# A change to a kernel

A Trainium2 kernel in raw Bass. Each change is traced through the code before it is run; then its result is given, and at the end why.

## The inputs

From the reference program:

~~~python
kernel_name = 'mk_prb_d1_jaxref_r4_38bd3c'
_drawn_inputs = setup_inputs
def setup_inputs(seed: int=0):
    np.random.seed(seed)
    _w = jnp.asarray
    def _L0_attn_setup():
        import jax, jax.numpy as jnp
        import numpy as np
        K_FACTOR = 0.5
        key = jax.random.key(seed)
        k1, k2, k3, k4 = jax.random.split(key, 4)
        B, S, H, I = (1, 512, 1024, 2752)
        x = jax.random.normal(k1, (B, S, H), dtype=jnp.float32)
        w_gate = jax.random.normal(k2, (I, H), dtype=jnp.float32) * 0.02
        w_up = jax.random.normal(k3, (I, H), dtype=jnp.float32) * 0.02
        w_down = jax.random.normal(k4, (H, I), dtype=jnp.float32) * 0.02
        return {'x': x, 'w_gate': w_gate, 'w_up': w_up, 'w_down': w_down}
    _L0_attn_in = _L0_attn_setup()
    def _L0_ffn_setup():
        import jax, jax.numpy as jnp
        import numpy as np
        HID, INT, LAT, NE, K = (1024, 2048, 512, 8, 2)
        LN_EPS = 1e-05
        def _layernorm(x, gamma, beta):
            mu = jnp.mean(x, axis=-1, keepdims=True)
            var = jnp.var(x, axis=-1, keepdims=True)
            return (x - mu) * jax.lax.rsqrt(var + LN_EPS) * gamma + beta
        key = jax.random.key(seed)
        ks = jax.random.split(key, 8)
        s = lambda d: 1.0 / np.sqrt(d)
        return {'hidden_states': jax.random.normal(ks[0], (4, 512, HID), jnp.float32), 'gate_w': jax.random.normal(ks[1], (HID, NE), jnp.float32) * s(HID), 'up_w': jax.random.normal(ks[2], (HID, INT), jnp.float32) * s(HID), 'down_w': jax.random.normal(ks[3], (INT, HID), jnp.float32) * s(INT), 'fc1_w': jax.random.normal(ks[4], (HID, LAT), jnp.float32) * s(HID), 'fc2_w': jax.random.normal(ks[5], (LAT, HID), jnp.float32) * s(LAT), 'expert_w': jax.random.normal(ks[6], (LAT, LAT), jnp.float32), 'ln_gamma': jnp.ones((HID,), jnp.float32), 'ln_beta': jnp.zeros((HID,), jnp.float32)}
    _L0_ffn_in = _L0_ffn_setup()
    _d = {'L0_attn_x': _L0_attn_in['x'], 'L0_attn_w_gate': _L0_attn_in['w_gate'], 'L0_attn_w_up': _L0_attn_in['w_up'], 'L0_attn_w_down': _L0_attn_in['w_down'], 'L0_ffn_gate_w': _L0_ffn_in['gate_w'], 'L0_ffn_up_w': _L0_ffn_in['up_w'], 'L0_ffn_down_w': _L0_ffn_in['down_w'], 'L0_ffn_fc1_w': _L0_ffn_in['fc1_w'], 'L0_ffn_fc2_w': _L0_ffn_in['fc2_w'], 'L0_ffn_expert_w': _L0_ffn_in['expert_w'], 'L0_ffn_ln_gamma': _L0_ffn_in['ln_gamma'], 'L0_ffn_ln_beta': _L0_ffn_in['ln_beta']}
    _x0 = _d['L0_attn_x']
    _d['L0_attn_x'] = jax.random.normal(jax.random.fold_in(jax.random.key(seed), 1), (4, 512, 1024), dtype=_x0.dtype)
    del _x0
    return _d
def setup_inputs(seed=0):
    import zlib
    import numpy as np
    out = dict(_drawn_inputs(seed))
    spreads = {'L0_ffn_ln_gamma': (1.0, 0.2), 'L0_ffn_ln_beta': (0.0, 0.1)}
    factors = {}
    for name, (base, spread) in spreads.items():
        noise = np.random.default_rng([zlib.crc32(name.encode()), seed]).standard_normal(out[name].shape)
        drawn = base * np.exp(spread * noise) if base else spread * noise
        out[name] = jnp.asarray(drawn.astype(out[name].dtype))
    for name, factor in factors.items():
        out[name] = (out[name] * factor).astype(out[name].dtype)
    return out
~~~

## The kernel

This version passes the check below. Parts that the changes do not touch are left out, as marked.

~~~python
from contextlib import ExitStack
import numpy as np
import concourse.bass as bass
from concourse import mybir
F32 = mybir.dt.float32
F32R = mybir.dt.float32r
I32 = mybir.dt.int32
U8 = mybir.dt.uint8
BF16 = mybir.dt.bfloat16
I16 = mybir.dt.int16
ALU = mybir.AluOpType
ACT = mybir.ActivationFunctionType
AX = mybir.AxisListType
P = 128
N = 512
TOKENS, HID = 2048, 1024
GATED, SHARED, LATENT, EXPERTS = 2752, 2048, 512, 8
KEPT = GATED - GATED // 2
EPS = 1e-5
TILES = N // P
BLOCKS = TOKENS // N
HK = HID // P
LK = LATENT // P
GK = -(-GATED // P)
# ... lines 25 to 39 stand in the diff
for _s, (_name, _n) in enumerate(STEPS):
    START[_name], END[_name], SET[_name] = _m, _m + _n - 1, _s % 2
    _m += _n
GRANULES = _m
ENDS = sorted(END.values())
# ... lines 45 to 50 stand in the diff
    FILLED[key] = len(FILLED)
# ... lines 52 to 61 stand in the diff
for _t in range(TILES):
    _fill(("out", 0, _t), _t)
for _t in range(TILES):
    for _h in range(2):
        _fill(("token", _t, _h), 2 * (_t % 2) + _h)
# ... lines 67 to 74 stand in the diff
    bank, use = USE[key]
# ... lines 76 to 102 stand in the diff
            return ctx.enter_context(nc.sbuf_tensor(name, shape, dt))
        def over(name, shape, dt, offset):
            return nc.alloc_sbuf_tensor_at(name, shape, dt, offset=offset)
# ... lines 106 to 122 stand in the diff
        positive = sb("positive", [P, GK, TILES, P], U8)
        rows = sb("rows", [P, 2, HID], F32)
        relu2 = rows[:, :, :].rearrange("p a (b n) -> p (a b) n", n=N)
        gamma_all = sb("gamma_all", [P, HID], F32)
        beta_all = sb("beta_all", [P, HID], F32)
        ident = sb("ident", [P, P], F32)
        junk_v = sb("junk_v", [P, GK, P], U8)
        junk_s = sb("junk_s", [P, GK, P], BF16)
# ... lines 131 to 140 left out
        top = sb("top", [P, TILES, 8], F32)
# ... lines 142 to 147 left out
        banks = [ctx.enter_context(nc.psum_tensor(f"bank{i}", [P, N], F32)) for i in range(8)]
        raw_loaded = [sem(f"raw_loaded{i}") for i in range(RING)]
# ... lines 150 to 152 left out
        hi_ready = sem("hi_ready")
        lo_ready = sem("lo_ready")
        granule_used = sem("granule_used")
        bank_filled = sem("bank_filled")
        bank_emptied = [sem(f"bank_emptied{i}") for i in range(8)]
        operand_hi = sem("operand_hi")
        hidden_lo = sem("hidden_lo")
        silu_done = sem("silu_done")
        signs_done = sem("signs_done")
        mag_ready = sem("mag_ready")
        route_ready = sem("route_ready")
# ... lines 164 to 169 stand in the diff
        prod_ready = sem("prod_ready")
        norm_step = sem("norm_step")
        std_ready = sem("std_ready")
        apply_step = sem("apply_step")
        tokens_ready = sem("tokens_ready")
        stored = sem("stored")
        def source(m):
# ... lines 177 to 193 stand in the diff
            n = P if k < GK - 1 else LAST
            return w_down[k * P:k * P + n, i * N:(i + 1) * N], n, N
        def rows_of(t):
            return rows[:, t % 2, :]
        block = ctx.enter_context(nc.Block())
        @block.sync
# ... lines 200 to 218 stand in the diff
                    load_granule(m + RING)
                    for t in range(TILES):
                        if m == RESIDUAL_LOAD[t]:
                            if t < 2:
                                sp.wait_ge(hidden_lo, (b + 1) * SC * TILES + 1)
                            else:
                                sp.wait_ge(apply_step, b * 4 * TILES + 4 * (t - 1))
                            load_rows(b, t)
                        if m == TOKENS_LOAD[t]:
                            if t < 2:
                                sp.wait_ge(apply_step, b * 4 * TILES + 4 * (t + 3))
# ... lines 230 to 232 left out
                for t in range(TILES):
                    bank, value = emptied(b, ("out", 1, t))
# ... lines 235 to 240 left out
            sp.wait_ge(stored, 16 * (TILES * BLOCKS + 1))
        @block.gpsimd
        def _(pool):
            pool.memset(ident[:, :], 0.0).then_inc(ident_ready, 1)
# ... lines 245 to 274 stand in the diff
                act.activation(std[:, t:t + 1], var[:, t:t + 1], ACT.Sqrt).then_inc(std_ready, 1)
            def count(b, k, n, t):
# ... lines 277 to 281 left out
            def turn_tokens(t, fills):
                for h in range(2):
                    act.wait_ge(bank_filled, fills[h])
                    half = HK // 2
                    act.activation(tok[0][:, h * half:(h + 1) * half, t * P:(t + 1) * P],
                                   banks[2 * (t % 2) + h][:, :].rearrange("p (k n) -> p k n", n=P),
                                   ACT.Copy).then_inc(operand_hi, 1)
            def read_step(b, name):
                kind, i = name
# ... lines 291 to 297 stand in the diff
                        act.wait_ge(bank_filled, filled(b, (*name, t)))
                        if i < GC - 1:
                            act.activation(mag[:, 4 * i:4 * i + 4, t, :],
                                           banks[bank][:, :].rearrange("p (k n) -> p k n", n=P),
                                           ACT.Silu).then_inc(bank_emptied[bank], 1)
                        else:
# ... lines 304 to 313 stand in the diff
                        act.wait_ge(bank_filled, filled(b, (*name, t)))
                        act.activation(relu2[:, t, :], banks[bank][:, :], ACT.Relu).then_inc(bank_emptied[bank], 1)
                        act.wait_ge(bank_emptied[bank], emptied(b, (*name, t))[1])
                        act.activation(hidden[0][:, i % 2 * TILES + t, :], relu2[:, t, :],
                                       ACT.Square).then_inc(operand_hi, 1)
                    if kind == "routed":
                        act.wait_ge(bank_filled, filled(b, (*name, t)))
# ... lines 321 to 332 stand in the diff
                        if m - n in SEARCH_AT:
                            count(b, SEARCH_AT[m - n], n, t)
                    for t in range(TILES):
                        if m == NORM_AT[t]:
                            standard(TILES + 8 * b + t, t)
                        if m == TOKENS_AT[t]:
# ... lines 339 to 349 stand in the diff
                pe.matmul(out, left[0], right[0], start=first, stop=False)
                pe.matmul(out, left[0], right[1], start=False, stop=False)
                return pe.matmul(out, left[1], right[0], start=False, stop=last)
            def wait_bank(b, key):
                bank, value = emptied(b, key)
                pe.wait_ge(bank_emptied[bank], value - 1)
            def turn_token(t):
                for h in range(2):
                    for k in range(HK // 2):
                        last = pe.transpose(banks[2 * (t % 2) + h][:, k * P:(k + 1) * P],
# ... lines 360 to 370 stand in the diff
                m = START[name] + k
                _, n, width = source(m)
                r = m % RING
                pe.wait_ge(lo_ready, b * GRANULES + m + 1)
# ... lines 375 to 385 stand in the diff
                if kind == "out" and i == 0:
                    bank, value = emptied(b, ("turn", 0, k))
                    pe.wait_ge(bank_emptied[bank], value)
                right = [part[0:n, r, 0:width] for part in w]
                for t in range(TILES):
# ... lines 391 to 394 left out
                    if kind in ("gate", "up"):
                        last = product(out[:, 0:width], [p[:, k, s] for p in tok], right, k == 0, k == count - 1)
# ... lines 397 to 407 stand in the diff
                if k < count - 1:
                    last.then_inc(granule_used, 1)
            for s in bank_emptied:
# ... lines 411 to 429 stand in the diff
                            t = TURN_AFTER.index(k)
                            pe.wait_ge(tokens_ready, TILES * (b + 1) + t + 1)
# ... lines 432 to 435 left out
        def _(dve):
# ... lines 437 to 448 left out
            def normalise(e, t, loads):
                dve.wait_ge(rows_loaded[t % 2], 16 * loads)
                moments(e, t, rows_of(t))
                inverse(e, t)
                dve.tensor_scalar(rows_of(t), rows_of(t), mv[:, t, 0:1], rstd[:, t:t + 1], ALU.subtract,
                                  ALU.mult).then_inc(tokens_ready, 1)
            def turn_tokens(t, highs):
                for h in range(2):
                    half = HK // 2
                    bank = 2 * (t % 2) + h
                    s = slice(t * P, (t + 1) * P)
                    dve.wait_ge(operand_hi, highs + h + 1)
# ... lines 461 to 471 stand in the diff
                        bank, value = emptied(b, ("gate", c, t))
                        dve.wait_ge(bank_emptied[bank], value)
# ... lines 474 to 477 left out
                for i, (ks, ns) in enumerate(parts):
                    dve.tensor_scalar(positive[:, ks, :, ns], mag[:, ks, :, ns], 0.0, 2.0, ALU.is_ge,
                                      ALU.mult).then_inc(signs_done, 1)
                    dve.wait_ge(signs_done, b * (GC + 1) + c + i + 1)
                    bits = mag[:, ks, :, ns].bitcast(I32)
                    dve.tensor_scalar(bits, bits, 0x7FFFFFFF, None, ALU.bitwise_and).then_inc(mag_ready, 1)
# ... lines 484 to 493 stand in the diff
                if kind == "gate":
                    read_gate(b, i)
# ... lines 496 to 509 stand in the diff
                        over_bank, over_value = emptied(b, ("routed" if i < 2 else "shared", i % 2, t))
                        dve.wait_ge(bank_emptied[over_bank], over_value)
                        dve.tensor_tensor(acc[:, t, cols], banks[bank][:, :], acc[:, t, cols],
# ... lines 513 to 543 stand in the diff
                dve.wait_ge(search, at)
                dve.scalar_tensor_tensor(out=step[:, :], in0=cnt[:, :], scalar=float(PAD + 1), in1=cand[:, :],
                                         op0=ALU.is_le, op1=ALU.mult).then_inc(search, 1)
# ... lines 547 to 558 left out
            def drop_ties(b):
# ... lines 560 to 574 left out
                with dve.If(excess > 0):
# ... lines 576 to 591 left out
                    for t in range(TILES):
# ... lines 593 to 598 left out
                                                 op0=ALU.is_le, op1=ALU.mult)
                        dve.drain()
# ... lines 601 to 619 stand in the diff
                    dve.wait_ge(bank_filled, filled(b, ("out", i, t)))
# ... lines 621 to 623 left out
            def apply_norm(b, t):
                at = (b * TILES + t) * 4
# ... lines 626 to 633 left out
                dve.tensor_tensor(acc[:, t, :], acc[:, t, :], rows_of(t), ALU.add).then_inc(apply_step, 1)
            dve.sem_inc(norm_step, 1)
# ... lines 636 to 644 stand in the diff
                    if m in READ_AT:
                        read_step(b, READ_AT[m])
# ... lines 647 to 653 stand in the diff
                            settle(b, SEARCH_AT[m] - 1)
                        search_bit(b, SEARCH_AT[m])
# ... lines 656 to 663 stand in the diff
                                bank, value = emptied(b, ("shared", i, t))
                                dve.wait_ge(bank_emptied[bank], value)
# ... lines 666 to 669 left out
                        if m == TOKENS_AT[t]:
# ... lines 671 to 680 stand in the diff
                    if m == OUT1 + RING:
                        add_out(b, 0)
                add_out(b, 1)
def kernel(**inputs):
    import concourse.bacc as bacc
    from concourse.bass_utils import run_bass_kernel_spmd
# ... lines 687 to 702 stand in the diff
~~~

## The check

Each version is built for the chip and then run in the instruction-level simulator with its race detector on. The run must end, and the outputs must be finite and agree with the reference within bounds. A version can fail by a data race, a semaphore race, a deadlock, NaN or inf, wrong values, a read of memory that it has not written, or a refusal by the build. The simulator fills memory that was never written with NaN and refuses most reads of bytes that still belong to an earlier tile.

## Change 1, to the kernel above

~~~diff
--- before.py
+++ after.py
@@ -25,15 +25,15 @@
 LAST = GATED - (GK - 1) * P
 PAD = P - LAST
 GC = -(-GATED // N)
-GATE_TAIL = GATED - (GC - 1) * N
+TAIL = GATED - (GC - 1) * N
 SC = SHARED // N
 RING = 4
 BITS = 31
 STEPS = [(("gate", c), HK) for c in range(GC)]
-STEPS += [(("latent", 0), HK), (("hidden", 0), HK), (("expert", 0), LK), (("hidden", 1), HK),
+STEPS += [(("latent", 0), HK), (("hidden", 0), HK), (("hidden", 1), HK),
           (("routed", 0), LK), (("routed", 1), LK), (("shared", 0), HK), (("shared", 1), HK),
           (("hidden", 2), HK), (("hidden", 3), HK), (("shared", 2), HK), (("shared", 3), HK)]
-STEPS += [(("up", c), HK) for c in range(GC)]
+STEPS += [(("up", c), HK) for c in range(GC - 1)]
 STEPS += [(("out", 0), GK), (("out", 1), GK)]
 START, END, SET = {}, {}, {}
 _m = 0
@@ -45,6 +45,7 @@
 INNER = GRANULES - len(STEPS)
 TURN_AFTER = [5, 9, 13, 17]
 AHEAD = 4
+TURN_LEAD = 5
 FILLED, USE = {}, {}
 USES = [0] * 8
 def _fill(key, bank):
@@ -52,10 +53,11 @@
     USE[key] = (bank, USES[bank])
     USES[bank] += 1
 for _name, _n in STEPS[:-2]:
+    if _name == ("up", GC - 2):
+        for _c in range(AHEAD):
+            _fill(("turn", 0, _c), _c)
     for _t in range(TILES):
         _fill((*_name, _t), 4 * SET[_name] + _t)
-for _c in range(AHEAD):
-    _fill(("turn", 0, _c), 4 + _c % 4)
 for _k in range(GK):
     if _k + AHEAD < GK:
         _fill(("turn", 0, _k + AHEAD), 4 + (_k + AHEAD) % 4)
@@ -67,8 +69,13 @@
 for _t in range(TILES):
     _fill(("out", 1, _t), 4 + _t)
 FILLS = len(FILLED)
-FIRST_FILLS = 2 * TILES
-FIRST_USES = [2, 2, 2, 2, 0, 0, 0, 0]
+FIRST = [("token", 0), ("token", 1), ("weights", 0), ("token", 2), ("token", 3), ("weights", 1)]
+FIRST_AT, _m = {}, 0
+for _key in FIRST:
+    FIRST_AT[_key] = _m
+    _m += 2 if _key[0] == "token" else LK
+FIRST_FILLS = _m
+FIRST_USES = [2, 2, 2, 2, 2, 2, 2, 2]
 def filled(b, key):
     return FIRST_FILLS + b * FILLS + FILLED[key] + 1
 def emptied(b, key):
@@ -76,27 +83,52 @@
     return bank, 1 + FIRST_USES[bank] + b * USES[bank] + use + 1
 def released(b, m):
     return RING + b * INNER + sum(1 for x in range(m + 1) if x not in ENDS)
+UP0, OUT0, OUT1 = START[("up", 0)], START[("out", 0)], START[("out", 1)]
+HIGH_FROM = {"latent": 0, "hidden": LK, "turn": LK + SC * TILES, "token": LK + SC * TILES + GK}
+HIGHS = LK + SC * TILES + GK + 2 * TILES
+def highs(b, kind, n):
+    return 2 * TILES + b * HIGHS + HIGH_FROM[kind] + n
 READ_AT = {END[name] + RING: name for name, _ in STEPS if name[0] not in ("up", "out")}
-READ_UP_AT = {END[("up", c)] + (RING if c < GC - 1 else 1): ("up", c) for c in range(GC)}
-SEARCH_FROM = END[("gate", GC - 1)] + RING + 1
-UP0, OUT0, OUT1 = START[("up", 0)], START[("out", 0)], START[("out", 1)]
-SEARCH_AT = {SEARCH_FROM: 0}
+READ_UP_AT = {END[("up", c)] + (RING if c < GC - 2 else 1): ("up", c) for c in range(GC - 1)}
+SEARCH_AT = {END[("gate", GC - 1)] + RING + 1: 0}
 while len(SEARCH_AT) < BITS:
-    SEARCH_AT[max(SEARCH_AT) + (4 if max(SEARCH_AT) < UP0 else 3)] = len(SEARCH_AT)
-SEARCH_END = max(SEARCH_AT) + 3
-PRODUCT_AT = {max(SEARCH_END + 6 + g, END[("up", g)] + RING + 1): g for g in range(GC - 1)}
-PRODUCT_AT[OUT0 + 1] = GC - 1
+    _last = max(SEARCH_AT)
+    SEARCH_AT[_last + (3 if _last >= UP0 or len(SEARCH_AT) % 2 else 4)] = len(SEARCH_AT)
+SEARCH_FROM, SEARCH_END = min(SEARCH_AT), max(SEARCH_AT) + 3
+MASK_AT = {SEARCH_END + 1: 0, SEARCH_END + 2: 1, SEARCH_END + 3: 2, SEARCH_END + 4: GC - 1}
+MASK_AT[max(SEARCH_END + 5, END[("up", 3)] + RING + 1)] = 3
+MASK_AT[OUT0 + 2] = 4
+GATED_AT = {OUT0 - TURN_LEAD + c: c for c in range(GK)}
+TURNED_AT = {OUT0 - TURN_LEAD + 3 + c: c for c in range(AHEAD)}
+TURNED_AT.update({OUT0 + c: c for c in range(AHEAD, GK)})
+assert len(GATED_AT) == GK and len(MASK_AT) == GC
+SQUARE_AT = {END[("hidden", i)] + RING + 1 + t: (i, t) for i in range(SC) for t in range(TILES)}
+GPSIMD_HI = [m for m in range(SEARCH_FROM, OUT0) if m % 3 == 1]
 NORM_AT = [OUT0 + 2 + 3 * t for t in range(TILES)]
 TOKENS_AT = [OUT0 + 18, OUT0 + 20, OUT1 + 10, OUT1 + 14]
-RESIDUAL_LOAD = [UP0 + 8, UP0 + 9, NORM_AT[0] + 3, NORM_AT[1] + 3]
+RESIDUAL_LOAD = [UP0 + 10, UP0 + 11, NORM_AT[0] + 3, NORM_AT[1] + 3]
 TOKENS_LOAD = [OUT0 + 14, OUT0 + 15, OUT1 + 7, OUT1 + 11]
 VECTOR_TILES = (0, 1)
 SCALAR_TILES = tuple(t for t in range(TILES) if t not in VECTOR_TILES)
 NV, NS = len(VECTOR_TILES), len(SCALAR_TILES)
+def scalar_his(b, m):
+    return b * (GRANULES - len(GPSIMD_HI)) + sum(1 for x in range(m + 1) if x not in GPSIMD_HI)
+def ring_slot_free(eng, raw_loaded, granule_used, bank_filled, b, m):
+    eng.wait_ge(raw_loaded[m % RING], 16 * (b * (GRANULES // RING) + m // RING + 1))
+    before = m - RING
+    if before == -1:
+        eng.wait_ge(bank_filled, FIRST_FILLS + b * FILLS)
+    elif before < 0:
+        eng.wait_ge(granule_used, b * INNER + RING + before + 2)
+    elif before in ENDS:
+        name = next(s for s in END if END[s] == before)
+        eng.wait_ge(bank_filled, filled(b, (*name, TILES - 1)))
+    else:
+        eng.wait_ge(granule_used, released(b, before))
 def searched(k):
     return 1 + k * (3 + NV)
 SEARCHES = searched(BITS) + TILES + 4
-def program(nc, x, w_gate, w_up, w_down, up_w, down_w, fc1_w, expert_w, fc2_w, gamma, beta, y):
+def program(nc, x, w_gate, w_up, w_down, up_w, down_w, fc1_w, expert_w, fc2_w, gamma, beta, routed_w, y):
     ctx = ExitStack()
     with ctx:
         def sb(name, shape, dt):
@@ -106,17 +138,20 @@
         def sem(name):
             return ctx.enter_context(nc.semaphore(name))
         size = GK * TILES * P * 4
-        base = -(-nc.sbuf_base // 32) * 32
-        acc_at, a_at, u_at = base, base + TILES * HID * 4, base + TILES * HID * 4 + size
-        u_size = 4 * HK * N * 4 // 2 + 2 * LK * N * 4
-        sb("regions", [P, (TILES * HID * 4 + size + max(size, u_size)) // 4], F32)
+        acc_at = -(-nc.sbuf_base // 32) * 32
+        a_at = acc_at + TILES * HID * 4
+        u_at = a_at + size
+        sb("regions", [P, (TILES * HID * 4 + 2 * size) // 4], F32)
         acc = over("acc", [P, TILES, HID], F32, acc_at)
         latent = [over(f"latent{i}", [P, LK, N], F32R, acc_at + i * LK * N * 4) for i in range(2)]
         mag = over("mag", [P, GK, TILES, P], F32, a_at)
         prod = over("prod", [P, GK, TILES, P], F32, u_at)
         prod_t = [over("prod_t0", [P, GK, N], F32R, a_at), over("prod_t1", [P, GK, N], F32R, u_at)]
         hidden = [over(f"hidden{i}", [P, HK, N], F32R, u_at + i * HK * N * 4) for i in range(2)]
-        expert = [over(f"expert{i}", [P, LK, N], F32R, u_at + 2 * HK * N * 4 + i * LK * N * 4) for i in range(2)]
+        expert_raw = over("expert_raw", [P, LK, N], F32, a_at)
+        fc2_raw = over("fc2_raw", [P, LK, HID], F32, a_at + LK * N * 4)
+        expert = [over(f"expert{i}", [P, LK, N], F32R, a_at + (3 + i) * LK * N * 4) for i in range(2)]
+        fc2 = [over(f"fc2_{i}", [P, LK, HID], F32R, u_at + i * LK * HID * 4) for i in range(2)]
         tok = [sb(f"tok{i}", [P, HK, N], F32R) for i in range(2)]
         raw = sb("raw", [P, RING, N], F32)
         w = [sb(f"w{i}", [P, RING, N], F32R) for i in range(2)]
@@ -164,6 +199,12 @@
         search = sem("search")
         counted = sem("counted")
         squared = sem("squared")
+        gpsimd_hi = sem("gpsimd_hi")
+        first_loaded = sem("first_loaded")
+        first_hi = sem("first_hi")
+        first_lo = sem("first_lo")
+        first_sum = sem("first_sum")
+        routed_stored = sem("routed_stored")
         kept = sem("kept")
         masked = sem("masked")
         constants_set = sem("constants_set")
@@ -177,17 +218,15 @@
             name = max((s for s in START if START[s] <= m), key=lambda s: START[s])
             (kind, i), k = name, m - START[name]
             if kind in ("gate", "up"):
-                width = N if i < GC - 1 else GATE_TAIL + (EXPERTS if kind == "gate" else 0)
+                width = N if i < GC - 1 else TAIL + EXPERTS + TAIL
                 src = w_gate if kind == "gate" else w_up
                 return src[k * P:(k + 1) * P, i * N:i * N + width], P, width
             if kind == "latent":
                 return fc1_w[k * P:(k + 1) * P, :], P, N
-            if kind == "expert":
-                return expert_w[k * P:(k + 1) * P, :], P, N
             if kind == "hidden":
                 return up_w[k * P:(k + 1) * P, i * N:(i + 1) * N], P, N
             if kind == "routed":
-                return fc2_w[k * P:(k + 1) * P, i * N:(i + 1) * N], P, N
+                return routed_w[k * P:(k + 1) * P, i * N:(i + 1) * N], P, N
             if kind == "shared":
                 k += HK * (i // 2)
                 return down_w[k * P:(k + 1) * P, i % 2 * N:(i % 2 + 1) * N], P, N
@@ -200,19 +239,25 @@
         def _(sp):
             def load_granule(m):
                 src, n, width = source(m % GRANULES)
+                if m == START[("routed", 0)]:
+                    sp.wait_ge(routed_stored, 16)
                 sp.dma_start(raw[0:n, m % RING, 0:width], src).then_inc(raw_loaded[m % RING], 16)
             def load_rows(b, t):
                 sp.dma_start(rows_of(t), x[bass.ds(((b % BLOCKS) * TILES + t) * P, P), :])\
                   .then_inc(rows_loaded[t % 2], 16)
             for t in range(2):
                 load_rows(0, t)
+            sp.dma_start(expert_raw[:, :, :], expert_w.rearrange("(k p) n -> p k n", p=P)).then_inc(first_loaded, 16)
+            sp.dma_start(fc2_raw[:, :, :], fc2_w.rearrange("(k p) n -> p k n", p=P)).then_inc(first_loaded, 16)
             sp.dma_start(gamma_all[:, :], gamma.to_broadcast([P, HID])).then_inc(consts_loaded, 16)
             sp.dma_start(beta_all[:, :], beta.to_broadcast([P, HID])).then_inc(consts_loaded, 16)
             for m in range(RING):
                 load_granule(m)
             for t in range(2, TILES):
-                sp.wait_ge(bank_filled, 2 * (t - 2) + 2)
+                sp.wait_ge(bank_filled, FIRST_AT[("token", t - 2)] + 2)
                 load_rows(0, t)
+            sp.wait_ge(first_sum, 2 * LK)
+            sp.dma_start(routed_w.rearrange("(k p) n -> p k n", p=P), acc[:, :, :]).then_inc(routed_stored, 16)
             with sp.Fori(0, BLOCKS) as b:
                 for m in range(GRANULES):
                     sp.wait_ge(lo_ready, b * GRANULES + m + 1)
@@ -245,30 +290,43 @@
             pool.wait_ge(ident_ready, 1)
             pool.affine_select(out=ident[:, :], in_=ident[:, :], compare_op=ALU.not_equal, fill=1.0,
                                base=0, pattern=[[-1, P]], channel_multiplier=1).then_inc(ident_ready, 1)
+            for k in range(LK):
+                pool.wait_ge(first_hi, 2 * k + 1)
+                pool.tensor_tensor(expert[1][:, k, :], expert_raw[:, k, :], expert[0][:, k, :],
+                                   ALU.subtract).then_inc(first_lo, 1)
+                pool.wait_ge(first_hi, 2 * k + 2)
+                for h in range(2):
+                    s = slice(h * N, (h + 1) * N)
+                    pool.tensor_tensor(fc2[1][:, k, s], fc2_raw[:, k, s], fc2[0][:, k, s],
+                                       ALU.subtract).then_inc(first_lo, 1)
             with pool.Fori(0, BLOCKS) as b:
                 for m in range(GRANULES):
                     _, n, width = source(m)
                     r = m % RING
-                    pool.wait_ge(hi_ready, b * GRANULES + m + 1)
-                    pool.tensor_tensor(w[1][0:n, r, 0:width], raw[0:n, r, 0:width], w[0][0:n, r, 0:width],
-                                       ALU.subtract).then_inc(lo_ready, 1)
+                    words, hi, lo = (v[0:n, r, 0:width] for v in (raw, *w))
+                    if m in GPSIMD_HI:
+                        ring_slot_free(pool, raw_loaded, granule_used, bank_filled, b, m)
+                        pool.tensor_copy(hi, words).then_inc(gpsimd_hi, 1)
+                        pool.wait_ge(gpsimd_hi, b * len(GPSIMD_HI) + GPSIMD_HI.index(m) + 1)
+                    else:
+                        pool.wait_ge(hi_ready, scalar_his(b, m))
+                    pool.tensor_tensor(lo, words, hi, ALU.subtract).then_inc(lo_ready, 1)
+                    if m in SQUARE_AT:
+                        i, t = SQUARE_AT[m]
+                        pool.wait_ge(operand_hi, highs(b, "hidden", i * TILES + t + 1))
+                        pool.tensor_tensor(relu2[:, t, :], relu2[:, t, :], relu2[:, t, :],
+                                           ALU.mult).then_inc(squared, 1)
+                    if m in GATED_AT:
+                        c = GATED_AT[m]
+                        pool.wait_ge(masked, (b * GC + c // 4 + 1) * TILES)
+                        pool.tensor_tensor(prod[:, c, :, :], prod[:, c, :, :], mag[:, c, :, :],
+                                           ALU.mult).then_inc(prod_ready, 1)
         @block.scalar
         def _(act):
             def split(b, m):
                 _, n, width = source(m)
                 r = m % RING
-                act.wait_ge(raw_loaded[r], 16 * (b * (GRANULES // RING) + m // RING + 1))
-                before = m - RING
-                if before < 0:
-                    if before == -1:
-                        act.wait_ge(bank_filled, FIRST_FILLS + b * FILLS)
-                    else:
-                        act.wait_ge(granule_used, b * INNER + RING + before + 2)
-                elif before in ENDS:
-                    name = next(s for s in END if END[s] == before)
-                    act.wait_ge(bank_filled, filled(b, (*name, TILES - 1)))
-                else:
-                    act.wait_ge(granule_used, released(b, before))
+                ring_slot_free(act, raw_loaded, granule_used, bank_filled, b, m)
                 act.activation(w[0][0:n, r, 0:width], raw[0:n, r, 0:width], ACT.Copy).then_inc(hi_ready, 1)
             def standard(e, t):
                 act.wait_ge(norm_step, 5 * e + 5)
@@ -291,7 +349,7 @@
                 if kind == "latent":
                     act.wait_ge(stored, 16 * (b * TILES + 1))
                 if kind == "routed" and i == 0:
-                    act.wait_ge(route_ready, b + 1)
+                    act.wait_ge(route_ready, (b + 1) * (TILES + 1))
                 for t in range(TILES):
                     bank = USE[(*name, t)][0]
                     if kind == "gate":
@@ -304,10 +362,9 @@
                             act.activation(mag[:, GK - 2, t, :], banks[bank][:, 0:P], ACT.Silu).then_inc(silu_done, 1)
                             act.activation(mag[:, GK - 1, t, 0:LAST], banks[bank][:, P:P + LAST],
                                            ACT.Silu).then_inc(silu_done, 1)
-                    if kind in ("latent", "expert"):
+                    if kind == "latent":
                         act.wait_ge(bank_filled, filled(b, (*name, t)))
-                        to = latent if kind == "latent" else expert
-                        act.activation(to[0][:, t, :], banks[bank][:, :], ACT.Copy).then_inc(operand_hi, 1)
+                        act.activation(latent[0][:, t, :], banks[bank][:, :], ACT.Copy).then_inc(operand_hi, 1)
                     if kind == "hidden":
                         if t == 0:
                             act.wait_ge(hidden_lo, b * SC * TILES + i * TILES + 1)
@@ -321,12 +378,34 @@
                         act.activation(acc[:, t, i * N:(i + 1) * N], banks[bank][:, :], ACT.Copy,
                                        scale=route[:, t:t + 1]).then_inc(bank_emptied[bank], 1)
             act.sem_inc(stored, 16)
-            for t in range(TILES):
-                standard(t, t)
-                turn_tokens(t, [2 * t + 1, 2 * t + 2])
+            def first_parts(k):
+                act.wait_ge(first_loaded, 32)
+                act.activation(expert[0][:, k, :], expert_raw[:, k, :], ACT.Copy).then_inc(first_hi, 1)
+                act.activation(fc2[0][:, k, :], fc2_raw[:, k, :], ACT.Copy).then_inc(first_hi, 1)
+            def first_copy(h):
+                for t in range(LK):
+                    act.wait_ge(bank_filled, FIRST_AT[("weights", h)] + t + 1)
+                    act.activation(acc[:, t, h * N:(h + 1) * N], banks[4 + t][:, :], ACT.Copy).then_inc(bank_emptied[4 + t], 1)
+            def first_tokens(t):
+                turn_tokens(t, [FIRST_AT[("token", t)] + 1, FIRST_AT[("token", t)] + 2])
+            standard(0, 0)
+            first_parts(0)
+            first_parts(1)
+            standard(1, 1)
+            first_tokens(0)
+            first_parts(2)
+            first_parts(3)
+            first_tokens(1)
+            standard(2, 2)
+            standard(3, 3)
+            first_copy(0)
+            first_tokens(2)
+            first_tokens(3)
+            first_copy(1)
             with act.Fori(0, BLOCKS) as b:
                 for m in range(GRANULES):
-                    split(b, m)
+                    if m not in GPSIMD_HI:
+                        split(b, m)
                     if m in READ_AT:
                         read_step(b, READ_AT[m])
                     for n, t in enumerate(SCALAR_TILES):
@@ -339,11 +418,11 @@
                             standard(TILES + 8 * b + TILES + t, t)
                         if m == OUT1 + TURN_AFTER[t] + RING:
                             turn_tokens(t, [filled(b, ("token", t, h)) for h in range(2)])
-                    if OUT0 <= m < OUT0 + GK:
-                        c = m - OUT0
+                    if m in TURNED_AT:
+                        c = TURNED_AT[m]
                         n = P if c < GK - 1 else LAST
                         act.wait_ge(bank_filled, filled(b, ("turn", 0, c)))
-                        act.activation(prod_t[0][0:n, c, :], banks[4 + c % 4][0:n, :], ACT.Copy).then_inc(operand_hi, 1)
+                        act.activation(prod_t[0][0:n, c, :], banks[USE[("turn", 0, c)][0]][0:n, :], ACT.Copy).then_inc(operand_hi, 1)
         @block.tensor
         def _(pe):
             def product(out, left, right, first, last):
@@ -360,11 +439,11 @@
                                             rows_of(t)[:, (h * HK // 2 + k) * P:(h * HK // 2 + k + 1) * P], ident[:, :])
                     last.then_inc(bank_filled, 1)
             def turn_product(b, c):
+                bank = USE[("turn", 0, c)][0]
                 wait_bank(b, ("turn", 0, c))
-                if c % 4 == 0:
-                    pe.wait_ge(prod_ready, b * GC + c // 4 + 1)
-                for t in range(TILES):
-                    last = pe.transpose(banks[4 + c % 4][:, t * P:(t + 1) * P], prod[:, c, t, :], ident[:, :])
+                pe.wait_ge(prod_ready, b * GK + c + 1)
+                for t in range(TILES):
+                    last = pe.transpose(banks[bank][:, t * P:(t + 1) * P], prod[:, c, t, :], ident[:, :])
                 last.then_inc(bank_filled, 1)
             def granule(b, name, k, count):
                 kind, i = name
@@ -375,11 +454,8 @@
                 if kind == "gate" and i == 0 and k == 0:
                     for t in range(TILES):
                         pe.wait_ge(bank_emptied[t], 1 + FIRST_USES[t] + b * USES[t])
-                if kind == "expert":
+                if kind == "routed" and i == 0:
                     bank, value = emptied(b, ("latent", 0, k))
-                    pe.wait_ge(bank_emptied[bank], value)
-                if kind == "routed":
-                    bank, value = emptied(b, ("expert", 0, k))
                     pe.wait_ge(bank_emptied[bank], value)
                 if kind == "shared":
                     pe.wait_ge(hidden_lo, b * SC * TILES + HK * (i // 2) + k + 2)
@@ -397,11 +473,8 @@
                     elif kind in ("latent", "hidden"):
                         last = product(out[:, :], [p[:, r, s] for p in w], [p[:, k, :] for p in tok],
                                        k == 0, k == count - 1)
-                    elif kind == "expert":
-                        last = product(out[:, :], [p[:, r, s] for p in w], [p[:, k, :] for p in latent],
-                                       k == 0, k == count - 1)
                     else:
-                        left = {"routed": expert, "shared": hidden, "out": prod_t}[kind]
+                        left = {"routed": latent, "shared": hidden, "out": prod_t}[kind]
                         last = product(out[:, :], [p[0:n, k, s] for p in left], right, k == 0, k == count - 1)
                     if k == count - 1:
                         last.then_inc(bank_filled, 1)
@@ -411,19 +484,29 @@
                 pe.sem_inc(s, 1)
             pe.sem_inc(granule_used, RING)
             pe.wait_ge(ident_ready, 2)
-            for t in range(TILES):
-                pe.wait_ge(tokens_ready, t + 1)
-                if t >= 2:
-                    for h in range(2):
-                        pe.wait_ge(bank_emptied[2 * (t % 2) + h], 2)
-                turn_token(t)
+            for kind, i in FIRST:
+                if kind == "token":
+                    pe.wait_ge(tokens_ready, i + 1)
+                    if i >= 2:
+                        for h in range(2):
+                            pe.wait_ge(bank_emptied[2 * (i % 2) + h], 2)
+                    turn_token(i)
+                else:
+                    for k in range(LK):
+                        pe.wait_ge(first_lo, 3 * k + 2 + i)
+                        for t in range(LK):
+                            if k == 0 and i:
+                                pe.wait_ge(bank_emptied[4 + t], 2)
+                            last = product(banks[4 + t][:, :], [p[:, k, t * P:(t + 1) * P] for p in expert],
+                                           [p[:, k, i * N:(i + 1) * N] for p in fc2], k == 0, k == LK - 1)
+                            if k == LK - 1:
+                                last.then_inc(bank_filled, 1)
             with pe.Fori(0, BLOCKS) as b:
                 for name, count in STEPS:
-                    if name == ("out", 0):
-                        for c in range(AHEAD):
-                            turn_product(b, c)
                     for k in range(count):
                         granule(b, name, k, count)
+                        if 0 <= START[name] + k - (OUT0 - TURN_LEAD) < AHEAD:
+                            turn_product(b, START[name] + k - (OUT0 - TURN_LEAD))
                         if name == ("out", 0) and k + AHEAD < GK:
                             turn_product(b, k + AHEAD)
                         if name == ("out", 1) and k in TURN_AFTER:
@@ -461,11 +544,6 @@
                     dve.tensor_tensor(tok[1][:, h * half:(h + 1) * half, s],
                                       banks[bank][:, :].rearrange("p (k n) -> p k n", n=P),
                                       tok[0][:, h * half:(h + 1) * half, s], ALU.subtract).then_inc(bank_emptied[bank], 1)
-            HIGHS = 2 * LK + SC * TILES + GK + 2 * TILES
-            def highs(b, kind, n):
-                first = {"latent": 0, "hidden0": LK, "expert": LK + TILES, "hidden": 2 * LK + TILES,
-                         "turn": 2 * LK + SC * TILES, "token": 2 * LK + SC * TILES + GK}[kind]
-                return 2 * TILES + b * HIGHS + first + n
             def read_gate(b, c):
                 if c < GC - 1:
                     for t in range(TILES):
@@ -484,10 +562,8 @@
             def read_logits(b):
                 for t in range(TILES):
                     bank = USE[("gate", GC - 1, t)][0]
-                    dve.max(top[:, t, :], banks[bank][:, GATE_TAIL:GATE_TAIL + EXPERTS]).then_inc(bank_emptied[bank], 1)
-                for t in range(TILES):
-                    bank, value = emptied(b, ("gate", GC - 1, t))
-                    dve.wait_ge(bank_emptied[bank], value)
+                    dve.max(top[:, t, :], banks[bank][:, TAIL:TAIL + EXPERTS]).then_inc(route_ready, 1)
+                dve.wait_ge(route_ready, b * (TILES + 1) + TILES)
                 dve.tensor_tensor(route[:, :], top[:, :, 0], top[:, :, 1], ALU.add).then_inc(route_ready, 1)
             def read_step(b, name):
                 kind, i = name
@@ -496,14 +572,22 @@
                     if i == GC - 1:
                         read_logits(b)
                         dve.memset(mag[:, GK - 1, :, LAST:P], -1.0).then_inc(mag_ready, 1)
+                        dve.memset(prod[:, GK - 1, :, LAST:P], 0.0).then_inc(mag_ready, 1)
+                        for t in range(TILES):
+                            bank = USE[("gate", GC - 1, t)][0]
+                            for ks, ns, first in ((GK - 2, slice(0, P), TAIL + EXPERTS),
+                                                  (GK - 1, slice(0, LAST), TAIL + EXPERTS + P)):
+                                ins = dve.scalar_tensor_tensor(
+                                    out=prod[:, ks, t, ns], in0=positive[:, ks, t, ns], scalar=-1.0,
+                                    in1=banks[bank][:, first:first + ns.stop], op0=ALU.add, op1=ALU.mult)
+                                ins.then_inc(bank_emptied[bank] if ks == GK - 1 else kept, 1)
                 for t in range(TILES):
                     key = (*name, t)
                     bank, value = USE[key][0], emptied(b, key)[1]
                     cols = slice(i % 2 * N, (i % 2 + 1) * N)
-                    if kind in ("latent", "expert"):
-                        to = latent if kind == "latent" else expert
+                    if kind == "latent":
                         dve.wait_ge(operand_hi, highs(b, kind, t + 1))
-                        dve.tensor_tensor(to[1][:, t, :], banks[bank][:, :], to[0][:, t, :],
+                        dve.tensor_tensor(latent[1][:, t, :], banks[bank][:, :], latent[0][:, t, :],
                                           ALU.subtract).then_inc(bank_emptied[bank], 1)
                     if kind == "shared":
                         dve.wait_ge(bank_filled, filled(b, key))
@@ -513,31 +597,16 @@
                                           ALU.add).then_inc(bank_emptied[bank], 1)
                     if kind == "up":
                         dve.wait_ge(bank_filled, filled(b, key))
-                        if i < GC - 1:
-                            dve.scalar_tensor_tensor(out=prod[:, 4 * i:4 * i + 4, t, :],
-                                                     in0=positive[:, 4 * i:4 * i + 4, t, :], scalar=-1.0,
-                                                     in1=banks[bank][:, :].rearrange("p (k n) -> p k n", n=P),
-                                                     op0=ALU.add, op1=ALU.mult).then_inc(bank_emptied[bank], 1)
-                        else:
-                            dve.scalar_tensor_tensor(out=prod[:, GK - 2, t, :], in0=positive[:, GK - 2, t, :],
-                                                     scalar=-1.0, in1=banks[bank][:, 0:P],
-                                                     op0=ALU.add, op1=ALU.mult).then_inc(kept, 1)
-                            dve.scalar_tensor_tensor(out=prod[:, GK - 1, t, 0:LAST],
-                                                     in0=positive[:, GK - 1, t, 0:LAST], scalar=-1.0,
-                                                     in1=banks[bank][:, P:P + LAST],
-                                                     op0=ALU.add, op1=ALU.mult).then_inc(bank_emptied[bank], 1)
-                if kind == "up" and i == GC - 1:
-                    dve.memset(prod[:, GK - 1, :, LAST:P], 0.0).then_inc(kept, 1)
+                        dve.scalar_tensor_tensor(out=prod[:, 4 * i:4 * i + 4, t, :],
+                                                 in0=positive[:, 4 * i:4 * i + 4, t, :], scalar=-1.0,
+                                                 in1=banks[bank][:, :].rearrange("p (k n) -> p k n", n=P),
+                                                 op0=ALU.add, op1=ALU.mult).then_inc(bank_emptied[bank], 1)
                 if kind == "hidden":
                     for t in range(TILES):
                         n = i % 2 * TILES + t
-                        dve.wait_ge(operand_hi, highs(b, "hidden0" if i == 0 else "hidden",
-                                                      t + 1 if i == 0 else (i - 1) * TILES + t + 1))
-                        dve.tensor_tensor(relu2[:, t, :], relu2[:, t, :], relu2[:, t, :], ALU.mult).then_inc(squared, 1)
                         dve.wait_ge(squared, b * SC * TILES + i * TILES + t + 1)
                         dve.tensor_tensor(hidden[1][:, n, :], relu2[:, t, :], hidden[0][:, n, :],
                                           ALU.subtract).then_inc(hidden_lo, 1)
-            KEPT_STEPS = TILES + 1
             def settle(b, k):
                 at = b * SEARCHES + searched(k) + 1 + NV
                 dve.wait_ge(counted, (b * BITS + k + 1) * NS)
@@ -601,19 +670,16 @@
                         dve.scalar_tensor_tensor(out=mag[:, :, t, :], in0=junk_v[:, :, :], scalar=neg[:, t:t + 1],
                                                  in1=mag[:, :, t, :], op0=ALU.mult, op1=ALU.add)
                     dve.drain()
-            def gated_product(b, g):
+            def mask(b, g):
                 ks = slice(4 * g, min(4 * g + 4, GK))
-                at = b * KEPT_STEPS
-                for t in range(TILES):
-                    bank, value = emptied(b, ("up", g, t))
+                for t in range(TILES):
+                    bank, value = emptied(b, ("up", g, t) if g < GC - 1 else ("gate", g, t))
                     dve.wait_ge(bank_emptied[bank], value)
                     if g == GC - 1:
-                        dve.wait_ge(kept, at + TILES + 1)
+                        dve.wait_ge(kept, (b + 1) * TILES)
                     dve.scalar_tensor_tensor(out=prod[:, ks, t, :], in0=mag[:, ks, t, :], scalar=thr[:, t:t + 1],
                                              in1=prod[:, ks, t, :], op0=ALU.is_ge, op1=ALU.mult)\
                        .then_inc(masked, 1)
-                dve.wait_ge(masked, (b * GC + g + 1) * TILES)
-                dve.tensor_tensor(prod[:, ks, :, :], prod[:, ks, :, :], mag[:, ks, :, :], ALU.mult).then_inc(prod_ready, 1)
             def add_out(b, i):
                 for t in range(TILES):
                     bank = USE[("out", i, t)][0]
@@ -636,9 +702,11 @@
             dve.sem_inc(hidden_lo, 1)
             dve.memset(most[:, :], 0.0).then_inc(constants_set, 1)
             dve.wait_ge(constants_set, 1)
-            for t in range(TILES):
+            normalise(0, 0, 1)
+            for t in range(1, TILES):
                 normalise(t, t, t // 2 + 1)
-                turn_tokens(t, 2 * t)
+                turn_tokens(t - 1, 2 * (t - 1))
+            turn_tokens(TILES - 1, 2 * (TILES - 1))
             dve.wait_ge(consts_loaded, 32)
             with dve.Fori(0, BLOCKS) as b:
                 for m in range(GRANULES):
@@ -647,7 +715,7 @@
                     if m in READ_UP_AT:
                         read_step(b, READ_UP_AT[m])
                     if m == SEARCH_FROM:
-                        dve.wait_ge(mag_ready, (b + 1) * (GC + 2))
+                        dve.wait_ge(mag_ready, (b + 1) * (GC + 3))
                         dve.memset(thr[:, :], 0.0).then_inc(search, 1)
                     if m in SEARCH_AT:
                         if SEARCH_AT[m]:
@@ -656,8 +724,8 @@
                     if m == SEARCH_END:
                         settle(b, BITS - 1)
                         drop_ties(b)
-                    if m in PRODUCT_AT:
-                        gated_product(b, PRODUCT_AT[m])
+                    if m in MASK_AT:
+                        mask(b, MASK_AT[m])
                     for t in range(TILES):
                         if m == NORM_AT[t]:
                             for i in (2, 3):
@@ -671,10 +739,10 @@
                             normalise(TILES + 8 * b + TILES + t, t, 2 + 4 * b + 2 + t // 2 + 1)
                         if m == OUT1 + TURN_AFTER[t] + RING:
                             turn_tokens(t, highs(b, "token", 2 * t))
-                    if OUT0 <= m < OUT0 + GK:
-                        c = m - OUT0
+                    if m in TURNED_AT:
+                        c = TURNED_AT[m]
                         n = P if c < GK - 1 else LAST
-                        bank = 4 + c % 4
+                        bank = USE[("turn", 0, c)][0]
                         dve.wait_ge(operand_hi, highs(b, "turn", c + 1))
                         dve.tensor_tensor(prod_t[1][0:n, c, :], banks[bank][0:n, :], prod_t[0][0:n, c, :],
                                           ALU.subtract).then_inc(bank_emptied[bank], 1)
@@ -687,16 +755,18 @@
     a = {k: np.asarray(v) for k, v in inputs.items()}
     arrays = {
         "x": np.ascontiguousarray(a["L0_attn_x"].reshape(TOKENS, HID)),
-        "w_gate": np.ascontiguousarray(np.concatenate([a["L0_attn_w_gate"].T, a["L0_ffn_gate_w"]], axis=1)),
-        "w_up": np.ascontiguousarray(a["L0_attn_w_up"].T),
+        "w_gate": np.ascontiguousarray(np.concatenate(
+            [a["L0_attn_w_gate"].T, a["L0_ffn_gate_w"], a["L0_attn_w_up"][GATED - TAIL:].T], axis=1)),
+        "w_up": np.ascontiguousarray(a["L0_attn_w_up"][:GATED - TAIL].T),
         "w_down": np.ascontiguousarray(a["L0_attn_w_down"].T),
         "up_w": a["L0_ffn_up_w"], "down_w": a["L0_ffn_down_w"], "fc1_w": a["L0_ffn_fc1_w"],
-        "expert_w": a["L0_ffn_expert_w"], "fc2_w": a["L0_ffn_fc2_w"],
+        "expert_w": a["L0_ffn_expert_w"].T, "fc2_w": a["L0_ffn_fc2_w"],
         "gamma": a["L0_ffn_ln_gamma"].reshape(1, HID), "beta": a["L0_ffn_ln_beta"].reshape(1, HID),
     }
     nc = bacc.Bacc("TRN2", target_bir_lowering=False, num_devices=1)
     args = [nc.dram_tensor(f"{k}_dram", v.shape, F32, kind="ExternalInput").ap() for k, v in arrays.items()]
     y = nc.dram_tensor("y_dram", (TOKENS, HID), F32, kind="ExternalOutput").ap()
-    program(nc, *args, y)
+    routed_w = nc.dram_tensor("routed_w", (LATENT, HID), F32, kind="Internal").ap()
+    program(nc, *args, routed_w, y)
     r = run_bass_kernel_spmd(nc, [{f"{k}_dram": np.ascontiguousarray(v) for k, v in arrays.items()}], core_ids=[0])
     return r.results[0]["y_dram"].reshape(a["L0_attn_x"].shape)
~~~

### Trace

1. Hunks in order.
- `GATE_TAIL` becomes `TAIL`. The `expert` step is dropped, and `up` loses its sixth chunk.
- `("turn", 0, c)` fills for c < 4 move ahead of the last `up`, to banks 0..3.
- `FIRST`, `FIRST_AT`, `FIRST_FILLS` and `FIRST_USES` describe a start that also builds a fused weight.
- New tables `MASK_AT`, `GATED_AT`, `TURNED_AT`, `SQUARE_AT`, `GPSIMD_HI`; new helpers `scalar_his`, `ring_slot_free`.
- Regions: `expert_raw`, `fc2_raw`, `expert` over `a_at`; `fc2` over `u_at`.
- New semaphores: `gpsimd_hi`, `first_loaded`, `first_hi`, `first_lo`, `first_sum`, `routed_stored`.
- Sources: the gate tail is widened, and `routed` reads DRAM `routed_w`.
- SP: two weight loads, a wait on `first_sum`, a store of `acc` to `routed_w`, a wait on `routed_stored`.
- GpSimd: start low parts, some highs, squares, gated products.
- ACT: `first_parts`, `first_copy`, a reordered start.
- PE: start products, per-chunk `prod_ready`, `routed` from `latent`.
- DVE: logits on `route_ready`, tail `up` from the gate banks, `mask`.
- Host: weights concatenated, `expert_w` transposed, internal `routed_w`.

2. Numbers. GK = 22, LAST = 64, GC = 6, TAIL = 192. Gate is 0..47, latent 48..55, hidden0 56..63, hidden1 64..71, routed 72..79, shared and hidden 80..127, up 128..167, out0 168..189, out1 190..211. GRANULES = 212, a multiple of RING, so `GRANULES // RING` = 53 is exact.

3. Does the widened gate tail fit? The width is 192 + 8 + 192 = 392 columns, under one bank's 512. Host columns are 2752 + 8 + 192 = 2952 = 2560 + 392. The DVE slices are 200..328 and 328..392, which are the up columns. `w_up` keeps 2560 columns, five chunks. The layout agrees.

4. Do the regions fit? They were 16384 + 45056 + 49152 = 110592 bytes and are now 16384 + 90112 = 106496, so they shrink. `expert[1]` ends at a_at + 40960, inside 45056. `fc2` ends at u_at + 32768. Tail chunks 20 and 21 of `prod` start at u_at + 40960, clear of `hidden` (32768 bytes), so their early write during gate 5 does not meet `hidden`.

5. Start fills: token0 at 0, token1 at 2, weights0 at 4, token2 at 8, token3 at 10, weights1 at 12, total 16. Is the PE start order satisfiable?
- DVE runs normalise(0), normalise(1), turn(0), normalise(2), turn(1), normalise(3), turn(2), turn(3).
- ACT runs standard(0), parts 0 and 1, standard(1), tokens(0), parts 2 and 3, tokens(1), standard(2), standard(3), copy(0), tokens(2), tokens(3), copy(1).
- normalise(2) needs rows 2, whose load waits `bank_filled` 2 (token 0 turned). Standard(2) follows tokens(1), which needs only `tokens_ready` 2. Nothing is circular.

6. Start weights. GpSimd increments `first_lo` three times per k: expert at 3k+1, fc2 halves at 3k+2 and 3k+3. PE waits `3 * k + 2 + i`: for k=0 that is 2 and then 3, for k=3 that is 11 and then 12, with a total of 12. `first_hi` is 2k+1 and 2k+2, from the two ACT copies of `first_parts(k)`. `first_loaded` reaches 32 from two DMAs, and its waiter wants the full 32, as the Trainium skill's DMA page requires. The second weights pass waits `bank_emptied[4 + t]` >= 2, that is the initial 1 plus copy(0). These close.

7. Next, SP's new wait: `sp.wait_ge(first_sum, 2 * LK)`, value 8. Who raises `first_sum`? The eight copies of `first_copy`, four for each h, are the natural producers, since they write `acc`, which the store reads. Their text is `act.activation(acc[:, t, h * N:(h + 1) * N], banks[4 + t][:, :], ACT.Copy).then_inc(bank_emptied[4 + t], 1)`. That raises `bank_emptied` 4..7 to 3, which `FIRST_USES` of 2 for those banks agrees with. It does not raise `first_sum`.

8. Could another instruction raise it? PE's start products do `last.then_inc(bank_filled, 1)`. GpSimd's start does `first_lo`. ACT's first parts do `first_hi`. DVE's start is `normalise` and `turn_tokens`, which raise `tokens_ready`, `norm_step` and `bank_emptied`. `first_sum` is created in this change (`first_sum = sem("first_sum")`), and lines left out are lines the change does not touch, so none of them can name it. The name occurs twice in the diff: its creation and the SP wait. No increment exists.

9. Consequence by hand. SP issues rows 0 and 1, the weights, the constants, granules 0..3, then rows 2 and 3 once `bank_filled` passes 2 and 4. It then stops at `first_sum` >= 8 with the value 0. The loop holding `load_granule(m + RING)` is never entered. ACT splits granules 0..3 and GpSimd makes their lows. PE runs gate 0 with k = 0..3 and wants `lo_ready` 5. ACT at m=4 waits `raw_loaded[0]` >= 32, which only granule 4's DMA supplies. DVE reaches its first gate read at m = 11 and waits there. Every engine halts. SP's wait depends on nothing still to run, so this happens on every schedule.

10. Would a race come earlier? Before the stop, writes go to `tok`, `raw`, `w`, banks 0..7, `acc`, the start overlays and `rows`. Gate 0's first write into banks 0..3 waits `bank_emptied[t]` >= 3. Row slots are reloaded only after the turn that read them. `mag` and `prod`, which overlay the start operands, are not written, since gate 0 never finishes. No unordered pair was found there.

11. A later place. In block 0 ACT writes `latent[0]`, in the bytes of `acc`, at m = 59 after `act.wait_ge(stored, 16 * (b * TILES + 1))`, already met by `act.sem_inc(stored, 16)`. The only wait on `routed_stored` is SP's, before granule 72. The store's read of `acc` is therefore not ordered through `routed_stored` against that write, a possible race. The stop in step 9 keeps it from being reached.

12. Build legality. GpSimd's new operands are all in SBUF. The tail `scalar_tensor_tensor` has one PSUM tensor input. Matmul operands stay in float32r. Nothing printed invites a refusal.

13. Weighing: the missing increment of `first_sum` is certain and is met before the main loop loads a fifth granule. The `latent` over `acc` overlap is second and out of reach. The forecast is a deadlock with SP waiting on `first_sum`.

Verdict before the run: it deadlocks (chance of passing: 2 in 100).

### Result

The version deadlocked.

~~~text
DeadlockException: Deadlock detected!
simulate(): machine quiescent with 30 timeline(s) still parked — deadlock:
  core 0 I-1129: parked on SemWait { wait: SyncWait { sync_type: semaphore, id: 108, ant_name: Some("hi_ready"), wait_mode: sem_ge_reg, wait_value: None, wait_reg: Some("Pool_tmp_1126") }, receive_overhead_ns: 35 }
  core 0 I-2511: parked on SemWait { wait: SyncWait { sync_type: semaphore, id: 100, ant_name: Some("raw_loaded0"), wait_mode: sem_ge_reg, wait_value: None, wait_reg: Some("Activation_tmp_2507") }, receive_overhead_ns: 4 }
  core 0 I-4691: parked on SemWait { wait: SyncWait { sync_type: semaphore, id: 109, ant_name: Some("lo_ready"), wait_mode: sem_ge_reg, wait_value: None, wait_reg: Some("PE_tmp_4688") }, receive_overhead_ns: 29 }
  core 0 I-82: parked on SemWait { wait: SyncWait 
~~~

## Trying a fix

Steps 7 to 9 found it: SP stops at `first_sum`. Pool's `hi_ready`, Activation's `raw_loaded0` and PE's `lo_ready` waits follow; I-82 is cut. SP can await both copies through `bank_emptied[4..7]` at 3, counts already raised. Step 11's `latent` write gets a `routed_stored` wait.

~~~diff
--- before.py
+++ after.py
@@ -204,5 +204,4 @@
         first_hi = sem("first_hi")
         first_lo = sem("first_lo")
-        first_sum = sem("first_sum")
         routed_stored = sem("routed_stored")
         kept = sem("kept")
@@ -257,5 +256,6 @@
                 sp.wait_ge(bank_filled, FIRST_AT[("token", t - 2)] + 2)
                 load_rows(0, t)
-            sp.wait_ge(first_sum, 2 * LK)
+            for t in range(LK):
+                sp.wait_ge(bank_emptied[4 + t], 3)
             sp.dma_start(routed_w.rearrange("(k p) n -> p k n", p=P), acc[:, :, :]).then_inc(routed_stored, 16)
             with sp.Fori(0, BLOCKS) as b:
@@ -348,4 +348,5 @@
                 kind, i = name
                 if kind == "latent":
+                    act.wait_ge(routed_stored, 16)
                     act.wait_ge(stored, 16 * (b * TILES + 1))
                 if kind == "routed" and i == 0:
~~~

Each of banks 4 to 7 reaches 3 from PE's initial 1 and two copies. Further increments need granules that SP loads after its wait, so none can be miscounted. The new `routed_stored` wait follows an already issued store and cannot close a cycle. The remaining risk is a fault in the long main loop, which the deadlock hid; the counts recounted there for `route_ready`, `mag_ready` and `kept` agree, so a pass is more likely. Chance of passing: 85 in 100.

The patched version deadlocked.

~~~text
DeadlockException: Deadlock detected!
simulate(): machine quiescent with 31 timeline(s) still parked — deadlock:
  core 0 I-10316: parked on SemWait { wait: SyncWait { sync_type: semaphore, id: 126, ant_name: Some("search"), wait_mode: sem_ge_reg, wait_value: None, wait_reg: Some("Activation_tmp_3094") }, receive_overhead_ns: 4 }
  core 0 I-10407: parked on DeviceAcquire { device: Engine { engine: DVE, component: WAIT_STAGE }, role: OTHER, parts: DeviceParts { mask: 65535, mode: 0 } }
  core 0 I-1477: parked on SemWait { wait: SyncWait { sync_type: semaphore, id: 108, ant_name: Some("hi_ready"), wait_mode: sem_ge_reg, wait_value: None, wait_reg: Some("Pool_tmp_1474") }, receive_overhead_ns: 35 }
  core 0 I-1479: parked on DeviceAcquire { device: Engine { engine: Pool, component: WAIT_STAGE }, role: OTHER, parts: DeviceParts { mask: 65535, mode: 0 } }
[cut]
~~~

### A second try, on top of the first

The `first_sum` fault is gone; another that it hid shows. Activation waits on `search`, Pool on `hi_ready`; DVE's wait is cut. `SQUARE_AT` puts hidden 0's squares at Pool's m = 68 to 71, and DVE at m = 67 awaits all four. Activation halts in `count` at 69 for DVE's search bit; Pool makes high 70 itself but needs Activation's 71. Hidden 1 and 3 repeat it. The patch puts every square at m = END + RING, where Activation has split and read before it counts; spreading four from there, with DVE's wait where it is, would still fail at 75, 107 and 115. Read alongside: `routed` 0's copies at m = 79 overwrite `latent` bytes in `acc` that PE's `routed` 1 (76 to 79) still reads, so they need its last fill.

~~~diff
--- before.py
+++ after.py
@@ -103,5 +103,5 @@
 TURNED_AT.update({OUT0 + c: c for c in range(AHEAD, GK)})
 assert len(GATED_AT) == GK and len(MASK_AT) == GC
-SQUARE_AT = {END[("hidden", i)] + RING + 1 + t: (i, t) for i in range(SC) for t in range(TILES)}
+SQUARE_AT = {END[("hidden", i)] + RING: i for i in range(SC)}
 GPSIMD_HI = [m for m in range(SEARCH_FROM, OUT0) if m % 3 == 1]
 NORM_AT = [OUT0 + 2 + 3 * t for t in range(TILES)]
@@ -313,8 +313,9 @@
                     pool.tensor_tensor(lo, words, hi, ALU.subtract).then_inc(lo_ready, 1)
                     if m in SQUARE_AT:
-                        i, t = SQUARE_AT[m]
-                        pool.wait_ge(operand_hi, highs(b, "hidden", i * TILES + t + 1))
-                        pool.tensor_tensor(relu2[:, t, :], relu2[:, t, :], relu2[:, t, :],
-                                           ALU.mult).then_inc(squared, 1)
+                        i = SQUARE_AT[m]
+                        for t in range(TILES):
+                            pool.wait_ge(operand_hi, highs(b, "hidden", i * TILES + t + 1))
+                            pool.tensor_tensor(relu2[:, t, :], relu2[:, t, :], relu2[:, t, :],
+                                               ALU.mult).then_inc(squared, 1)
                     if m in GATED_AT:
                         c = GATED_AT[m]
@@ -352,4 +353,5 @@
                 if kind == "routed" and i == 0:
                     act.wait_ge(route_ready, (b + 1) * (TILES + 1))
+                    act.wait_ge(bank_filled, filled(b, ("routed", 1, TILES - 1)))
                 for t in range(TILES):
                     bank = USE[(*name, t)][0]
~~~

At 67, 75, 107 and 115 Pool needs only highs already made and Activation's read, which precedes its `count`, so DVE always gets its four squares. The `squared` and `operand_hi` totals are unchanged. At m = 79 Activation waits for PE's granule 79, whose high part Pool makes itself, so no cycle forms. The remaining risk is a race or a bound in the late gated products, where `masked` counts arrive out of group order but seem ordered through PE. Chance of passing: 77 in 100.

The patched version passed the check.

The run confirms that both deadlocks are gone; the patched version was not run on a chip. It cures them. The `routed_stored` and `routed` 1 waits passed, but no run tested either alone. The patch gives up spreading the squares over four granules. "Hidden 1 and 3 repeat it" leaves out hidden 2: its third square stood at granule 110, which also wants Activation's split after it halts at 108. The wait inside `count` stands in lines left out; the message names its semaphore, `search`, but not the granule. The `masked` waits count calls and not groups: at c = 12 the count of 16 can be met by group 5 in place of group 3, and the ring and PE's wait for the turned chunks order that product after its mask.

## Why change 1 failed

Two faults stood in a row. The deciding rule comes from the code: a wait for a value that no instruction supplies does not end. Before the change SP had no such wait: there was no start store. A chip would hang too (not run).

The second rule: a loop that carries both ring work and side work must not put the side work at a later granule than the one at which its reader stands, when the ring work in between needs an engine that waits for that reader. Before the change DVE made each square itself, just before it subtracted, so no other engine's progress stood between.

For the third place, which no message reported, the rule is that a bank fill orders only the products up to it. Before the change `routed` read `expert`, outside `acc`, and the `latent` bytes were no longer read when the routed copies wrote there.

The trace in hindsight. The forecast before the first run was right. Steps 7 to 9 decided it: the producers, the missing increment, then the stop at granule 4; their counts recompute. No deciding step rested on left-out lines.

Apart from step 11, the trace stopped at the first halt. It did not set `SQUARE_AT` against `SEARCH_AT` and `GPSIMD_HI`, so it missed the second deadlock, which the first repair's run showed.

Step 11's doubt, the `routed_w` store reading `acc` while ACT writes `latent[0]` over it, was never reported by a run. The patched version orders the two with a wait. Whether the version without that wait would race stays untested, and so does the overlap at m = 79.

To carry over. When a change adds a semaphore, list every increment of that name and compare their sum with the wait. When it moves work to another engine, also walk each engine's loop to the granule at which the reader waits, and check that the moved work lies no later than what the blocked engines can still feed. After one deadlock is explained, trace on past it as if it were mended.
